# A change to a kernel

A Trainium2 kernel in raw Bass. Each change is traced through the code before it is run; then its result is given, and at the end why.

## The inputs

The reference program's inputs, by name, type and shape:

~~~text
L0_attn_x: float32 [4, 1024, 256]
L0_attn_miu_x: float32 [1, 1, 256]
L0_attn_lam: float32 [5, 1, 1, 256]
L0_attn_A: float32 [256, 160]
L0_attn_Bp: float32 [5, 32, 256]
L0_attn_td_miu: float32 [1, 1, 256]
L0_attn_tdA: float32 [256, 64]
L0_attn_tdB: float32 [64, 256]
L0_attn_u: float32 [4, 64]
L0_attn_Wk: float32 [256, 256]
L0_attn_Wv: float32 [256, 256]
L0_attn_Wr: float32 [256, 256]
L0_attn_Wo: float32 [256, 256]
L0_attn_Wg1: float32 [256, 160]
L0_attn_Wg2: float32 [160, 256]
L0_attn_gamma: float32 [256]
L0_attn_beta: float32 [256]
L0_ffn_Wr: float32 [256, 8]
L0_ffn_br: float32 [8]
L0_ffn_W1: float32 [8, 256, 512]
L0_ffn_b1: float32 [8, 512]
L0_ffn_W2: float32 [8, 512, 256]
L0_ffn_b2: float32 [8, 256]
~~~

## The kernel

This version passes the check below. Parts that the changes do not touch are left out, as marked.

~~~python
from contextlib import ExitStack
import numpy as np
import concourse.bass as bass
from concourse import mybir
F32 = mybir.dt.float32
F32R = mybir.dt.float32r
I32 = mybir.dt.int32
U32 = mybir.dt.uint32
ALU = mybir.AluOpType
ACT = mybir.ActivationFunctionType
AX = mybir.AxisListType
P = 128
NB, T, C = 4, 1024, 256
TOK = NB * T
CC = C // P
HEAD = 64
H2 = P // HEAD
NT = TOK // P
NCH = T // P
HID, E = 512, 8
HC = HID // P
LORA, NS = 32, 5
GR = NS * LORA
TDR = 64
GROUPS = CC * H2
EPS_LN = 1e-5
EPS_GN = 1e-5 * GROUPS
LEAF = 32
LEVELS = [0, 1, 2, 4, 8, 16]
UB = NB // 2
UN = UB * P
NU = 2 * NCH
FT = (TOK + E * (P - 1)) // P
FPT = FT // (NCH - 1)
MX, TDM, UU, LAM = [CC * n for n in range(4)]
NVEC = LAM + CC * NS
IDN, TRI, ONE = 0, P, 2 * P
NCONST = 3 * P
RANK8 = 0
TILE_AT = RANK8 + E * NT
TILE_NO = TILE_AT + E * NT
IOTA = TILE_NO + FT * (E - 1)
ROW = IOTA + P
SPARE = ROW + NT
NROUTE = SPARE + FT
CODES = NS * TOK
COLS = CC * UN
CHUNK_TOT = sum(COLS // B for B in (1, 2, 4, 8, 16, 32, 64))
NLEV = len(LEVELS)
NPAIR = NLEV + 2
LSTEP = 512 // (CC * UB)
NGROW = 7
NJ = 2 * NB
TC5 = NS * P
CSN, CRN = 64, 64
def seq(u, c):
    return 2 * c + u
def nth(u, c, n):
    return 2 * n + u + 1 if c == 0 else 5 * seq(u, c) + n + 1
def program(nc, io):
    with ExitStack() as ctx:
        def sb(name, shape, dt=F32):
            return ctx.enter_context(nc.sbuf_tensor(name, shape, dt))
# ... lines 64 to 70 left out
        wk, wr, wv, wo = (sb(n, [P, CC, C]) for n in ("wk", "wr", "wv", "wo"))
        wg1 = sb("wg1", [P, CC, GR])
        wg2 = sb("wg2", [P, 2, C])
        vec = sb("vec", [P, NVEC])
        gab = sb("gab", [P, 2, C])
# ... lines 76 to 78 left out
        S = sb("S", [P, 2, UB * CC, P])
# ... lines 80 to 83 left out
        dst_row = sb("dst_row", [P, FT], I32)
        spare = sb("spare", [P, FT])
        prob = sb("prob", [P, NT])
        expert = sb("expert", [1, FT], I32)
        small = sb("small", [P, 96])
        cd = sb("cd", [P, 2, NS, UN])
        mix = sb("mix", [P, 3, CC, UB, P])
        ba = sb("ba", [P, CC, UB, P])
        R = sb("R", [P, 2, CC, UB, P])
        K = sb("K", [P, 2, CC, UB, P])
        D = sb("D", [P, 2, 2 * CC * UN])
        V = sb("V", [P, 2, UB, C])
        tg = sb("tg", [P, 2, 2, UN])
        tw = sb("tw", [TDR, UN])
        AT = sb("AT", [P, 2, H2, CC, UB, P])
        AP_ = sb("AP_", [P, H2, CC, UB, LEAF])
        Ku = sb("Ku", [P, CC, UB, P])
        sq = sb("sq", [P, UB, C])
        yn = sb("yn", [P, UB, C])
        z = sb("z", [P, UB, C])
        Kt, zT = yn, sq
        res = sb("res", [P, 2, UB, C])
        xs = sb("xs", [P, 2, C])
        xsT = sb("xsT", [P, CC, P])
        hs = sb("hs", [P, HID])
# ... lines 109 to 113 left out
        PS = [ctx.enter_context(nc.psum_tensor(f"PS{n}", [P, 512], F32)) for n in range(4)]
        YB = ctx.enter_context(nc.psum_tensor("YB", [P, 1024], F32))
        G = PS[0:2]
        FA, FB = PS[2], PS[3]
        LL = ctx.enter_context(nc.psum_tensor("LL", [P, 1024], F32))
        L = [LL[:, 0:512], LL[:, 512:1024]]
        pairs = LL[:, :].rearrange("p (g n) -> p g n", n=LSTEP)
        Y, BB = YB[:, 0:512], YB[:, 512:1024]
        xn_d = nc.dram_tensor("xn_d", [1 + TOK, C], F32, kind="Internal").ap()
        ys_d = nc.dram_tensor("ys_d", [1 + TOK + FT * P, C], F32, kind="Internal").ap()
        cdh_d = nc.dram_tensor("cdh_d", [LORA, CODES], F32, kind="Internal").ap()
        cdl_d = nc.dram_tensor("cdl_d", [LORA, CODES], F32, kind="Internal").ap()
        at_d = nc.dram_tensor("at_d", [TOK, C], F32, kind="Internal").ap()
        s = {n: ctx.enter_context(nc.semaphore("s_" + n)) for n in (
# ... lines 128 to 130 left out
            "cr0 cr1 "
            "ba mm m x tA tw tB d km k vm v rm r gm tg "
            "ku lev a gr big spread "
            "kT kt y sq S_dec sm S_new gg va gv gy yg ym yb z zt zc om res0 res1 o st0 st1 "
            "xs0 xs1 b20 b21 fxt fx fhm fhc fht fh fym fy ys0 ys1 "
            "fg0 fg1 fg2 fg3 fa0 fa1 fa2 fa3 fs fl out").split()}
        def cvec(col, cc):
            return vec[:, col + cc:col + cc + 1]
        def flat(a):
            return a.rearrange("p b n -> p (b n)")
        def flat4(a):
            return a.rearrange("p c b n -> p (c b n)")
        def heads(a):
            return a.rearrange("p (g i) -> p g i", i=HEAD)
        def bcast(a, n):
            return a.rearrange("p (g o) -> p g o", o=1).broadcast_to([a.shape[0], a.shape[1], n])
        ident = con[:, IDN:IDN + P]
        aT = AT[:, 0].rearrange("p h c b n -> p (h c b n)")
        aT1 = AT[:, 1].rearrange("p h c b n -> p (h c b n)")
        rout = aT1[:, 0:NROUTE]
        xall = w1[:, 0:NT * C].rearrange("p (n c) -> p n c", n=NT)
        xxb = [D[:, u, :].rearrange("p (c n) -> p c n", c=CC) for u in range(2)]
        xtok = w2[:, 0:NT * C].rearrange("p (n c) -> p n c", n=NT)
        codes_f = [t[:, :, :, :, :].rearrange("p u c b n -> p (u c b n)")[:, 0:TC5] for t in (R, K)]
        cdf = cd[:, :, :, :].rearrange("p u s n -> p (u s n)")
        codes_h = [cdf[:, 2 * u * TC5:(2 * u + 1) * TC5] for u in range(2)]
        codes_l = [cdf[:, (2 * u + 1) * TC5:(2 * u + 2) * TC5] for u in range(2)]
        lgs = hs[:, 0:NT * E]
        wA = tg[:, 0, :, :].rearrange("p r n -> p (r n)")[:, 0:CC * GR].rearrange("p (c n) -> p c n", c=CC)
        wrt = hs[:, 256:256 + CC * E].rearrange("p (c n) -> p c n", c=CC)
        braw = mix[:, :, :, :, :].rearrange("p s c b n -> p (s c b n)")[:, 0:NS * C].rearrange("p (s n) -> p s n", s=NS)
        mhalf = small[:, 59:60]
        omx = small[:, 56:58]
        xdr = io["x"].rearrange("(j t p) c -> j p t c", j=NJ, t=4)
        xres = io["x"].rearrange("(u b k p) c -> k u p b c", u=2, b=UB, k=NCH)
        aout = at_d.rearrange("(u b k p) c -> k u p b c", u=2, b=UB, k=NCH)
        adr = at_d.rearrange("(b k p) c -> b p k c", b=NB, p=P)
        odr = io["out"].rearrange("(b k p) c -> b p k c", b=NB, p=P)
        xkr = xn_d[1:1 + TOK, :].rearrange("(j t p) c -> j p t c", j=NJ, t=4)
        ysr = ys_d[1:1 + TOK, :].rearrange("(b k p) c -> b p k c", b=NB, p=P)
        at_row = w1[:, 0:NT * P].rearrange("p (t n) -> p t n", n=P)
# ... lines 172 to 174 left out
        def xrow(j, shift):
            return xnT[:, :, j // 2, 512 * (j % 2) + shift:512 * (j % 2) + shift + 512]
        def moments_of(j):
            h = j % 2
            return (small[:, 64 * h:64 * h + 24].rearrange("p (t k) -> p t k", t=4),
                    small[:, 24 + 12 * h:32 + 12 * h].rearrange("p (t k) -> p t k", t=4),
                    small[:, 32 + 12 * h:36 + 12 * h], small[:, 88 + 4 * h:92 + 4 * h])
        def pair_of(j):
            return G if j % 2 == 0 else [FA, FB]
        def kept(d, j, t):
            return d[:, TC5 * (4 * j + t):TC5 * (4 * j + t + 1)]
        def xunit(u, c, shift):
            return xnT[:, :, UB * u:UB * (u + 1), c * P + shift:c * P + shift + P]
        def mixture(u, c, n):
            if (u, c) == (1, 0):
                return (yn, z, sq)[n % 3][:, :, :].rearrange("p b n -> p (b n)").rearrange("p (c b n) -> p c b n", c=CC, b=UB)
            return mix[:, n % 3, :, :, :]
        def mixed_in(u, c, n, cc):
            return mixture(u, c, n)[:, cc, :, :].rearrange("p b n -> p (b n)")
        def steps(u, c):
            if (u, c) == (1, 0):
                return xs[:, :, :].rearrange("p t c -> p (t c)").rearrange("p (c b n) -> p c b n", c=CC, b=UB)
            return ba[:, :, :, :]
        def totals(u, B):
            at = 0 if B == 1 else sum(COLS // b for b in (1, 2, 4, 8, 16, 32, 64) if b < B)
            return D[:, u, at:at + COLS // B]
        USE = {n: i for i, n in enumerate(("m0", "m1", "tw", "m2", "d", "k", "m3", "v", "m4", "r", "tg"))}
        def bank(u, c, name):
            return [FA, FB][USE[name] % 2] if (u, c) == (1, 0) else G[(USE[name] + u) % 2]
        def setup_done(eng):
            eng.wait_ge(s["sc"], NJ)
            eng.wait_ge(s["hm"], NJ)
            eng.wait_ge(s["h"], NJ)
            eng.wait_ge(s["hi"], NJ)
            eng.wait_ge(s["lo"], NJ)
            eng.wait_ge(s["ls"], 1)
        def tensor_program(pe):
# ... lines 212 to 222 left out
            def ln_logits(j):
                pe.wait_ge(s["tc"], j + 1)
                for t in range(4):
                    n = 4 * j + t
                    for cc in range(CC):
                        i1 = pe.matmul(L[0][:, n * E:(n + 1) * E], xrow(j, 1)[:, cc, t * P:(t + 1) * P], wrt[:, cc, :], start=(cc == 0), stop=(cc == 1))
                i1.then_inc(s["lg"])
# ... lines 230 to 239 left out
            def counts():
                oh = flat(res[:, 0, :, :])[:, 256:512]
                pe.wait_ge(s["step"], 8)
                pe.matmul(FA[:, 0:NT * E], con[:, TRI:TRI + P], oh, start=True, stop=True)
                pe.matmul(FB[:, 0:NT * E], con[:, ONE:ONE + P], oh, start=True, stop=True).then_inc(s["cnt"])
            def rows_of_tiles(g):
                pe.wait_ge(s["slot"], 6)
                pe.wait_ge(s["ohp"], g + 1)
                for t in range(8 * g, 8 * g + 8):
                    i1 = pe.matmul(Y[:, 0:FT], at_row[:, t, :], at_tile[:, t, :], start=(t == 0), stop=(t == NT - 1))
                if g == 3:
                    i1.then_inc(s["inv"])
            def mixed(u, c, n):
                q = seq(u, c)
                if n == 0:
                    pe.wait_ge(s[f"cr{u}"], CRN * (c + 1))
                    if q > 1:
                        pe.wait_ge(s["r"], q)
                    elif q:
                        pe.wait_ge(s["step"], 9)
                elif n == 1:
                    if q > 1:
                        pe.wait_ge(s["tg"], q)
                elif n == 2:
                    pe.wait_ge(s["m"], nth(u, c, 1))
                elif n == 3:
                    pe.wait_ge(s["d"], q + 1)
                else:
                    pe.wait_ge(s["m"], nth(u, c, 3))
                bk = bank(u, c, f"m{n}")
                for cc in range(CC):
                    i1 = pe.matmul(bk[:, cc * UN:(cc + 1) * UN], bst[:, n, cc * P:(cc + 1) * P], cd[:, u, n, :].bitcast(F32R), start=True, stop=True)
                i1.then_inc(s["mm"])
            def decay_down(u, c):
                q = seq(u, c)
                pe.wait_ge(s["x"], nth(u, c, 0))
                pe.wait_ge(s["m"], nth(u, c, 0))
                bk = bank(u, c, "tw")
                for cc in range(CC):
                    i1 = pe.matmul(bk[0:TDR, 0:UN], tdA[:, cc, :], mixed_in(u, c, 0, cc), start=(cc == 0), stop=(cc == 1))
                i1.then_inc(s["tA"])
            def decay_up(u, c):
                q = seq(u, c)
                pe.wait_ge(s["tw"], q + 1)
                bk = bank(u, c, "d")
                for cc in range(CC):
                    i1 = pe.matmul(bk[:, cc * UN:(cc + 1) * UN], tdB[:, cc * P:(cc + 1) * P], tw[:, :], start=True, stop=True)
                i1.then_inc(s["tB"])
            def project(u, c, name, w, n):
                for co in range(CC):
                    for cc in range(CC):
                        i1 = pe.matmul(bank(u, c, name)[:, co * UN:(co + 1) * UN], w[:, cc, co * P:(co + 1) * P], mixed_in(u, c, n, cc), start=(cc == 0), stop=(cc == 1))
                return i1
            def key(u, c):
                q = seq(u, c)
                pe.wait_ge(s["x"], nth(u, c, 1))
                pe.wait_ge(s["m"], nth(u, c, 2))
                project(u, c, "k", wk, 1).then_inc(s["km"])
            def value(u, c):
                q = seq(u, c)
                pe.wait_ge(s["x"], nth(u, c, 2))
                pe.wait_ge(s["k"], q + 1)
                bk = bank(u, c, "v")
                for b in range(UB):
                    for cc in range(CC):
                        i1 = pe.matmul(bk[:, b * C:(b + 1) * C], mixture(u, c, 2)[:, cc, b, :], wv[:, cc, :], start=(cc == 0), stop=(cc == 1))
                i1.then_inc(s["vm"])
            def receptance(u, c):
                q = seq(u, c)
                pe.wait_ge(s["x"], nth(u, c, 3))
                pe.wait_ge(s["v"], q + 1)
                project(u, c, "r", wr, 3).then_inc(s["rm"])
            def gate_down(u, c):
                q = seq(u, c)
                pe.wait_ge(s["x"], nth(u, c, 4))
                pe.wait_ge(s["m"], nth(u, c, 4))
                bk = bank(u, c, "tg")
                for k, (m0, m1) in enumerate(((0, P), (P, GR))):
                    for cc in range(CC):
                        i1 = pe.matmul(bk[0:m1 - m0, k * UN:(k + 1) * UN], wg1[:, cc, m0:m1], mixed_in(u, c, 4, cc), start=(cc == 0), stop=(cc == 1))
                i1.then_inc(s["gm"])
            def level(u, c, li):
                q = seq(u, c)
                if li == 0:
                    pe.wait_ge(s["ku"], q + 1)
                    pe.wait_ge(s["r"], q + 1)
                    if q:
                        pe.wait_ge(s["big"], 2 * q)
                else:
                    pe.wait_ge(s["a"], NLEV * q + li)
                    if li > 1:
                        pe.wait_ge(s["gr"], NGROW * q + li - 1)
                keys = Ku if li == 0 else K[:, u]
                for cc in range(CC):
                    for b in range(UB):
                        for k in range(P // LEAF):
                            at = slice(LEAF * k, LEAF * (k + 1))
                            for h in range(H2):
                                rows = slice(HEAD * h, HEAD * (h + 1))
                                now = R[rows, u, cc, b, at]
                                if li:
                                    B = LEVELS[li]
                                    now = now.rearrange("p (n h t) -> p n h t", h=2, t=B)[:, :, 1, :]
                                i1 = pe.matmul(pairs[at, (h * CC + cc) * UB + b, 0:LEAF if li == 0 else LEAF // 2], keys[rows, cc, b, at], now,
                                               start=True, stop=True, tile_position=(HEAD * h, LEAF * k))
                i1.then_inc(s["lev"])
            def block(u, c, B):
# ... lines 347 to 361 left out
            def key_back(u, c):
                q = seq(u, c)
                pe.wait_ge(s["gr"], NGROW * (q + 1))
                if q:
                    pe.wait_ge(s["o"], q)
                for b in range(UB):
                    for cc in range(CC):
                        i1 = pe.transpose(BB[:, b * C + cc * P:b * C + (cc + 1) * P], K[:, u, cc, b, :], ident)
                i1.then_inc(s["kT"])
            def read_out(u, c, b):
# ... lines 372 to 381 left out
                for cc in range(CC):
                    at = b * C + cc * P
                    pe.matmul(Y[:, at:at + P], R[:, u, cc, b, :], S[:, u, b * CC + cc, :], start=True, stop=False)
                    for h in range(H2):
                        i1 = pe.matmul(Y[:, at + HEAD * h:at + HEAD * (h + 1)], AT[:, u, h, cc, b, :],
                                       V[:, u, b, cc * P + h * HEAD:cc * P + (h + 1) * HEAD], start=False, stop=(h == H2 - 1))
                if b == UB - 1:
                    i1.then_inc(s["y"])
            def state(u, c):
                pe.wait_ge(s["kt"], seq(u, c) + 1)
                for b in range(UB):
                    for cc in range(CC):
                        for h in range(H2):
                            g = b * CC + cc
                            i1 = pe.matmul(BB[HEAD * h:HEAD * (h + 1), g * HEAD:(g + 1) * HEAD],
                                           Kt[:, b, cc * P + HEAD * h:cc * P + HEAD * (h + 1)], V[:, u, b, cc * P + h * HEAD:cc * P + (h + 1) * HEAD],
                                           start=True, stop=True, tile_position=(0, HEAD * h))
                i1.then_inc(s["sm"])
            def gate_up(u, c):
                q = seq(u, c)
                pe.wait_ge(s["tg"], q + 1)
                pe.wait_ge(s["S_new"], q + 1)
                for b in range(UB):
                    pe.matmul(BB[:, b * C:(b + 1) * C], tg[:, u, 0, b * P:(b + 1) * P], wg2[:, 0, :], start=True, stop=False)
                    i1 = pe.matmul(BB[:, b * C:(b + 1) * C], tg[0:GR - P, u, 1, b * P:(b + 1) * P], wg2[0:GR - P, 1, :], start=False, stop=True)
                i1.then_inc(s["gg"])
            def gated_back(u, c):
                pe.wait_ge(s["z"], seq(u, c) + 1)
                for b in range(UB):
                    for cc in range(CC):
                        i1 = pe.transpose(Y[:, b * C + cc * P:b * C + (cc + 1) * P], z[:, b, cc * P:(cc + 1) * P], ident)
                i1.then_inc(s["zt"])
            def output(u, c):
                pe.wait_ge(s["zc"], seq(u, c) + 1)
                for b in range(UB):
                    for cc in range(CC):
                        i1 = pe.matmul(BB[:, b * C:(b + 1) * C], zT[:, b, cc * P:(cc + 1) * P], wo[:, cc, :], start=(cc == 0), stop=(cc == 1))
                i1.then_inc(s["om"])
            number = {}
            def tokens(f):
                pe.wait_ge(s[f"xs{f % 2}"], 16 * (f // 2 + 1))
                if f == 0:
                    pe.wait_ge(s["ex"], 1)
                    pe.wait_ge(s["r"], 2)
                    pe.wait_ge(s["tg"], 2)
                else:
                    pe.wait_ge(s["fh"], f)
                for cc in range(CC):
                    i1 = pe.transpose(FA[:, cc * P:(cc + 1) * P], xs[:, f % 2, cc * P:(cc + 1) * P], ident)
                i1.then_inc(s["fxt"])
                number[f] = pe.value_load(expert[0:1, f:f + 1], min_val=0, max_val=E - 1)
            def hidden(f):
                pe.wait_ge(s["fx"], f + 1)
                if f:
                    pe.wait_ge(s["fy"], f)
                else:
                    pe.wait_ge(s["ew1"], 144)
                for cc in range(CC):
                    i1 = pe.matmul(FB[:, :], xsT[:, cc, :], w1[:, bass.ds(number[f] * (CC * HID) + cc * HID, HID)], start=(cc == 0), stop=(cc == 1))
                i1.then_inc(s["fhm"])
            def hidden_back(f):
                pe.wait_ge(s["fhc"], f + 1)
                for k in range(HC):
                    i1 = pe.transpose(FA[:, k * P:(k + 1) * P], hs[:, k * P:(k + 1) * P], ident)
                i1.then_inc(s["fht"])
            def down(f):
                pe.wait_ge(s["fh"], f + 1)
                if f == 0:
                    pe.wait_ge(s["ew2"], 128)
                for k in range(HC):
                    i1 = pe.matmul(FB[:, 0:C], hsT[:, k, :], w2[:, bass.ds(number[f] * (HC * C) + k * C, C)], start=(k == 0), stop=(k == HC - 1))
                i1.then_inc(s["fym"])
            for j in range(NJ + 1):
                if j < NJ:
                    ln_transpose(j)
                if j:
                    ln_logits(j - 1)
                    ln_codes(j - 1)
            counts()
            setup_done(pe)
            pe.wait_ge(s["bst"], 1)
            pe.wait_ge(s["w"], 192)
            mixed(0, 0, 0)
            mixed(1, 0, 0)
            mixed(0, 0, 1)
            mixed(1, 0, 1)
            decay_down(0, 0)
            decay_down(1, 0)
            mixed(0, 0, 2)
            decay_up(0, 0)
            rows_of_tiles(0)
            mixed(1, 0, 2)
            decay_up(1, 0)
            key(0, 0)
# ... lines 476 to 612 left out
        def vector_program(dve):
# ... lines 614 to 627 left out
            def normalise(j):
                st, mv, rs, nm = moments_of(j)
                dve.wait_ge(s["rs"], j + 1)
                dve.scalar_tensor_tensor(nm, mv[:, :, 0], -1.0, rs, ALU.mult, ALU.mult).then_inc(s["nm"])
                for t in (2, 3):
                    i1 = dve.tensor_scalar(xtok[:, 4 * j + t, :], xall[:, 4 * j + t, :], mv[:, t, 0:1], rs[:, t:t + 1], ALU.subtract, ALU.mult)
                i1.then_inc(s["xnd"])
            def shifted(j):
                dve.wait_ge(s["tc"], j + 1)
                dve.wait_ge(s["sc"], j + 1)
                for cc in range(CC):
                    i1 = dve.scalar_tensor_tensor(xxb[j % 2][:, cc, :], xrow(j, 0)[:, cc, :], cvec(MX, cc), xxb[j % 2][:, cc, :], ALU.mult, ALU.add)
                i1.then_inc(s["xx"])
            def low_codes(j):
                dve.wait_ge(s["hi"], j + 1)
                if j > 1:
                    dve.wait_ge(s[f"cl{j % 2}"], CSN * (j // 2))
                dve.tensor_tensor(codes_l[j % 2].bitcast(F32R), codes_f[j % 2], codes_h[j % 2], ALU.subtract).then_inc(s["lo"])
            def logits():
                dve.wait_ge(s["lg"], NJ)
                dve.tensor_tensor(Lg, L[0][:, 0:NT * E].rearrange("p (t e) -> p t e", e=E),
                                  brr[:, :].rearrange("p (o e) -> p o e", o=1).broadcast_to([P, NT, E]), ALU.add).then_inc(s["ls"])
            def weights():
                dve.wait_ge(s["c2"], 80)
                dve.tensor_copy(bst[:, :, :], braw).then_inc(s["step"])
                dve.wait_ge(s["step"], 1)
                at = slice(2 * LORA, 4 * LORA)
                dve.tensor_tensor(bst[at, :, :], braw[at, :, :], bst[at, :, :].bitcast(F32), ALU.subtract).then_inc(s["bst"])
            def centred():
                mwv = small[:, 48:56]
                wv3 = wv[:, :, :].rearrange("p c (h i) -> p (c h) i", i=HEAD)
                dve.wait_ge(s["w"], 192)
                dve.tensor_reduce(mwv, wv3, AX.X, ALU.add).then_inc(s["step"])
                dve.wait_ge(s["step"], 2)
                dve.tensor_scalar(mwv, mwv, 1.0 / HEAD, None, ALU.mult).then_inc(s["step"])
                dve.wait_ge(s["step"], 3)
                dve.tensor_tensor(wv3, wv3, bcast(mwv, HEAD), ALU.subtract).then_inc(s["wvc"])
            def area(n):
                return flat(res[:, n // 2, :, :])[:, 256 * (n % 2):256 * (n % 2) + 256].rearrange("p (t e) -> p t e", e=E)
            ex, oh, pre, tot = (area(n) for n in range(4))
            Lg = lgs.rearrange("p (t e) -> p t e", e=E)
            m1 = small[:, 0:NT]
            tl, en = small[:, 32:40], small[:, 40:48]
            rank8 = rout[:, RANK8:RANK8 + NT * E].rearrange("p (t e) -> p t e", e=E)
            def step(n, i1):
                i1.then_inc(s["step"])
                dve.wait_ge(s["step"], n)
            def probabilities():
                dve.wait_ge(s["ls"], 1)
                step(4, dve.tensor_reduce(m1, Lg, AX.X, ALU.max))
                dve.tensor_tensor(ex, Lg, bcast(m1, E), ALU.subtract).then_inc(s["step"])
                dve.wait_ge(s["exp"], 1)
                step(6, dve.tensor_reduce(m1, ex, AX.X, ALU.add))
                dve.reciprocal(m1, m1).then_inc(s["step"])
                dve.wait_ge(s["step"], 7)
                dve.tensor_tensor(ex, ex, bcast(m1, E), ALU.mult).then_inc(s["ve"])
                dve.wait_ge(s["ve"], NJ + 1)
                dve.tensor_reduce(prob[:, :], ex, AX.X, ALU.max).then_inc(s["ve"])
# ... lines 686 to 690 left out
                dve.wait_ge(s["ve"], NJ + 4)
                dve.tensor_reduce(m1, oh, AX.X, ALU.max).then_inc(s["ve"])
                dve.wait_ge(s["ve"], NJ + 5)
                dve.tensor_tensor(oh, rank8, bcast(m1, E), ALU.is_equal).then_inc(s["step"])
            def totals_of_tiles():
                dve.wait_ge(s["cnt"], 1)
                dve.tensor_copy(pre, FA[:, 0:NT * E].rearrange("p (t e) -> p t e", e=E))
                step(9, dve.tensor_copy(tot, FB[:, 0:NT * E].rearrange("p (t e) -> p t e", e=E)))
                for e in range(E):
                    i1 = dve.tensor_tensor_scan(ex[:, :, e], tot[:, :, e], tot[:, :, e], 0.0, ALU.add, ALU.bypass)
                step(10, i1)
            def tiles_of_experts():
                cnt = ex[:, NT - 1, :]
                cmp = lgs.rearrange("p (e j) -> p e j", e=E)
                tile_at = rout[:, TILE_AT:TILE_AT + E * NT].rearrange("p (e j) -> p e j", e=E)
                step(11, dve.tensor_tensor(cmp, bcast(cnt, NT), tile_at, ALU.is_gt))
                step(12, dve.tensor_reduce(tl, cmp, AX.X, ALU.add))
                step(13, dve.tensor_tensor_scan(en, tl, tl, 0.0, ALU.add, ALU.bypass))
                step(14, dve.tensor_tensor(tl, en, tl, ALU.subtract))
                step(15, dve.tensor_scalar(tl, tl, float(P), None, ALU.mult))
            def places():
                step(16, dve.tensor_tensor(pre, pre, ex, ALU.add))
                step(17, dve.tensor_tensor(pre, pre, tot, ALU.subtract))
                step(18, dve.tensor_tensor(pre, pre, tl.rearrange("p (o e) -> p o e", o=1).broadcast_to([P, NT, E]), ALU.add))
            def slots():
                step(19, dve.tensor_tensor(pre, pre, oh, ALU.mult))
                step(20, dve.tensor_reduce(m1, pre, AX.X, ALU.add))
                dve.tensor_copy(slot[:, :], m1).then_inc(s["slot"])
            def places_of_tiles():
                dve.wait_ge(s["slot"], 1)
# ... lines 721 to 730 left out
            def at_rows(g):
                iota = rout[:, IOTA:IOTA + P].rearrange("p (o n) -> p o n", o=1).broadcast_to([P, 8, P])
                dve.tensor_tensor(at_row[:, 8 * g:8 * g + 8, :], iota, bcast(placef[:, 1, 8 * g:8 * g + 8], P), ALU.is_equal).then_inc(s["ohp"])
            def rows_of_tiles():
                dve.wait_ge(s["inv"], 1)
                dve.tensor_copy(src_row[:, :], Y[:, 0:FT]).then_inc(s["srow"])
                dve.scalar_tensor_tensor(spare[:, :], Y[:, 0:FT], 0.0, rout[:, SPARE:SPARE + FT], ALU.is_equal, ALU.mult).then_inc(s["drow"])
                dve.wait_ge(s["drow"], 1)
                dve.tensor_tensor(dst_row[:, :], spare[:, :], Y[:, 0:FT], ALU.add).then_inc(s["drow"])
            def experts_of_tiles():
                tno = rout[0:1, TILE_NO:TILE_NO + FT * (E - 1)].rearrange("p (j e) -> p j e", e=E - 1)
                w2c = flat(res[0:1, 1, :, :])[:, 0:FT * (E - 1)].rearrange("p (j e) -> p j e", e=E - 1)
                ef = small[0:1, 0:FT]
                dve.wait_ge(s["slot"], 1)
                step(21, dve.tensor_tensor(w2c, tno, en[0:1, 0:E - 1].rearrange("p (o e) -> p o e", o=1).broadcast_to([1, FT, E - 1]), ALU.is_ge))
                step(22, dve.tensor_reduce(ef, w2c, AX.X, ALU.add))
                dve.tensor_copy(expert[:, :], ef).then_inc(s["ex"])
            def difference(u, c):
                q = seq(u, c)
                dve.tensor_tensor(steps(u, c), xunit(u, c, 0), xunit(u, c, 1), ALU.subtract).then_inc(s["ba"])
            def mixed(u, c, n):
                q = seq(u, c)
                dve.wait_ge(s["mm"], nth(u, c, n))
                dve.wait_ge(s["ba"], q + 1)
                if n == 0:
                    if q > 1:
                        dve.wait_ge(s["rm"], q)
                elif n == 1:
                    if q > 1:
                        dve.wait_ge(s["gm"], q)
                elif n == 2:
                    if q > 1:
                        dve.wait_ge(s["vm"], q)
                elif n == 3:
                    dve.wait_ge(s["tA"], q + 1)
                else:
                    dve.wait_ge(s["km"], q + 1)
                bk = bank(u, c, f"m{n}")
                for cc in range(CC):
                    i1 = dve.scalar_tensor_tensor(
                        mixed_in(u, c, n, cc), bk[:, cc * UN:(cc + 1) * UN], cvec(LAM + CC * n, cc),
                        steps(u, c)[:, cc, :, :].rearrange("p b n -> p (b n)"), ALU.add, ALU.mult)
                i1.then_inc(s["m"])
            def added(u, c, n):
                dve.wait_ge(s["m"], nth(u, c, n))
                buf = mixture(u, c, n)
                dve.tensor_tensor(buf, buf, xunit(u, c, 1), ALU.add).then_inc(s["x"])
            def key(u, c):
                q = seq(u, c)
                dve.wait_ge(s["km"], q + 1)
                dve.wait_ge(s["d"], q + 1)
                if q > 1:
                    dve.wait_ge(s["kT"], q - 1)
                dve.scalar_tensor_tensor(flat4(K[:, u]), D[:, u, 0:COLS], 1.0, bank(u, c, "k")[:, :], ALU.min, ALU.mult).then_inc(s["k"])
            def level(u, c, li):
                q = seq(u, c)
                dve.wait_ge(s["lev"], NPAIR * q + li + 1)
                if li:
                    dve.wait_ge(s["a"], NLEV * q + li)
                elif q:
                    dve.wait_ge(s["spread"], q)
                to = AP_[:, :, :, :, :].rearrange("p h c b n -> p (h c b) n")
                if li == 0:
                    m = msk[:, 0:1, :].broadcast_to([P, GROUPS * UB, LEAF])
                    dve.copy_predicated(to, m, pairs[:, :, 0:LEAF]).then_inc(s["a"])
                else:
                    B = LEVELS[li]
                    n = LEAF // (2 * B)
                    to = to.rearrange("p g (n h t) -> p g n h t", h=2, t=B)[:, :, :, 1, :]
                    m = msk[:, li, 0:LEAF // 2].rearrange("p (o n t) -> p o n t", o=1, t=B).broadcast_to([P, GROUPS * UB, n, B])
                    dve.copy_predicated(to, m, pairs[:, :, 0:LEAF // 2].rearrange("p g (n t) -> p g n t", t=B)).then_inc(s["a"])
# ... lines 802 to 818 left out
            def levels(u, c, *of):
                for li in of:
                    level(u, c, li)
                    if li:
                        grow(u, c, LEVELS[li], li - 1)
# ... lines 824 to 834 left out
            def add_state(u, c):
                q = seq(u, c)
                dve.wait_ge(s["sm"], q + 1)
                dve.wait_ge(s["S_dec"], q + 1)
                for h in range(H2):
                    rows = slice(HEAD * h, HEAD * (h + 1))
                    Sh = S[rows, u, :, HEAD * h:HEAD * (h + 1)]
                    i1 = dve.tensor_tensor(Sh, Sh, heads(BB[rows, 0:UB * CC * HEAD]), ALU.add)
                i1.then_inc(s["S_new"])
            def variance(u, c):
                q = seq(u, c)
                dve.wait_ge(s["sq"], q + 1)
                dve.tensor_reduce(gv, heads(flat(sq)), AX.X, ALU.add).then_inc(s["va"])
                dve.wait_ge(s["va"], q + 1)
                dve.tensor_scalar(gv, gv, 1.0 / HEAD, EPS_GN, ALU.mult, ALU.add).then_inc(s["gv"])
            def normed(u, c):
                q = seq(u, c)
                dve.wait_ge(s["gy"], q + 1)
                dve.wait_ge(s["sm"], q + 1)
                dve.tensor_tensor(heads(flat(yn)), heads(Y[:, :]), bcast(gy, HEAD), ALU.mult).then_inc(s["yg"])
            def affine(u, c):
                q = seq(u, c)
                dve.wait_ge(s["yg"], q + 1)
                dve.tensor_tensor(yn[:, :, :], yn[:, :, :], gab[:, 0:1, :].broadcast_to([P, UB, C]), ALU.mult).then_inc(s["ym"])
                dve.wait_ge(s["ym"], q + 1)
                dve.tensor_tensor(yn[:, :, :], yn[:, :, :], gab[:, 1:2, :].broadcast_to([P, UB, C]), ALU.add).then_inc(s["yb"])
            def gated(u, c):
                q = seq(u, c)
                dve.wait_ge(s["gg"], q + 1)
                dve.wait_ge(s["yb"], q + 1)
                dve.tensor_tensor(flat(z), flat(yn), BB[:, :], ALU.mult).then_inc(s["z"])
            def out(u, c):
                dve.wait_ge(s["om"], seq(u, c) + 1)
                dve.wait_ge(s[f"res{u}"], 16 * (c + 1))
                r2 = flat(res[:, u, :, :])
                dve.tensor_tensor(r2, r2, BB[:, :], ALU.add).then_inc(s["o"])
            def expert_out(f):
                dve.wait_ge(s["fym"], f + 1)
                dve.wait_ge(s[f"b2{f % 2}"], 16 * (f // 2 + 1))
                if f > 1:
                    dve.wait_ge(s[f"ys{f % 2}"], 16 * (f // 2))
                dve.tensor_tensor(ys[:, f % 2, :], FB[:, 0:C], b2t[:, f % 2, :], ALU.add).then_inc(s["fy"])
            def sums(b, ks):
                dve.wait_ge(s[f"fa{b}"], 16)
                dve.wait_ge(s[f"fg{b}"], 16)
                for k in ks:
                    n = b * NCH + k
                    i1 = dve.scalar_tensor_tensor(fa[:, b, k, :], fg[:, b, k, :], prob[:, n:n + 1], fa[:, b, k, :], ALU.mult, ALU.add)
                return i1
# ... lines 884 to 1044 left out
        def scalar_program(act):
            def normalise(j):
                st, mv, rs, nm = moments_of(j)
                act.wait_ge(s["nm"], j + 1)
                for t in range(2):
                    i1 = act.activation(xtok[:, 4 * j + t, :], xall[:, 4 * j + t, :], ACT.Identity, bias=nm[:, t:t + 1], scale=rs[:, t:t + 1])
                i1.then_inc(s["xna"])
# ... lines 1052 to 1061 left out
            def codes(j):
                act.wait_ge(s["hm"], j + 1)
                if j > 1:
                    act.wait_ge(s["lo"], j - 1)
                act.activation(codes_f[j % 2].rearrange("p (t g) -> p t g", g=NS), YB[:, 0:TC5].rearrange("p (g t) -> p t g", g=NS), ACT.Tanh).then_inc(s["h"])
                act.wait_ge(s["h"], j + 1)
                if j > 1:
                    act.wait_ge(s[f"ch{j % 2}"], CSN * (j // 2))
                act.activation(codes_h[j % 2].bitcast(F32R), codes_f[j % 2], ACT.Copy).then_inc(s["hi"])
            def exponentials():
                ex = flat(res[:, 0, :, :])[:, 0:256]
                act.wait_ge(s["step"], 5)
                act.activation(ex, ex, ACT.Exp).then_inc(s["exp"])
            def decay_down(u, c):
                q = seq(u, c)
                act.wait_ge(s["tA"], q + 1)
                if q:
                    act.wait_ge(s["tB"], q)
                act.activation(tw[:, :], bank(u, c, "tw")[0:TDR, 0:UN], ACT.Tanh).then_inc(s["tw"])
            def decay(u, c):
                q = seq(u, c)
                act.wait_ge(s["tB"], q + 1)
                if q > 1:
                    act.wait_ge(s["gr"], NGROW * (q - 2) + 1)
                for cc in range(CC):
                    i1 = act.activation(D[:, u, cc * UN:(cc + 1) * UN], bank(u, c, "d")[:, cc * UN:(cc + 1) * UN], ACT.Exp, bias=cvec(TDM, cc))
                i1.then_inc(s["d"])
            def value(u, c):
                q = seq(u, c)
                act.wait_ge(s["vm"], q + 1)
                if q > 1:
                    act.wait_ge(s["sm"], q - 1)
                act.activation(flat(V[:, u, :, :]), bank(u, c, "v")[:, :], ACT.Copy).then_inc(s["v"])
            def receptance(u, c):
                q = seq(u, c)
                act.wait_ge(s["rm"], q + 1)
                if q > 1:
                    act.wait_ge(s["y"], q - 1)
                act.activation(flat4(R[:, u]), bank(u, c, "r")[:, :], ACT.Copy).then_inc(s["r"])
            def gate_down(u, c):
                q = seq(u, c)
                act.wait_ge(s["gm"], q + 1)
                if q > 1:
                    act.wait_ge(s["gg"], q - 1)
                for k, rows in enumerate((P, GR - P)):
                    i1 = act.activation(tg[0:rows, u, k, :], bank(u, c, "tg")[0:rows, k * UN:(k + 1) * UN], ACT.Tanh)
                i1.then_inc(s["tg"])
            def bonus(u, c):
                q = seq(u, c)
                act.wait_ge(s["k"], q + 1)
                if q:
                    act.wait_ge(s["lev"], NPAIR * (q - 1) + 1)
                for cc in range(CC):
                    i1 = act.activation(Ku[:, cc, :, :].rearrange("p b n -> p (b n)"), K[:, u, cc, :, :].rearrange("p b n -> p (b n)"),
                                        ACT.Copy, scale=cvec(UU, cc))
                i1.then_inc(s["ku"])
            def block(u, c, B):
                q = seq(u, c)
                act.wait_ge(s["lev"], NPAIR * q + NLEV + (1 if B == 32 else 2))
                if q > 1:
                    act.wait_ge(s["y"], q - 1)
                for s0 in range(0, P, 2 * B):
                    i1 = act.activation(AT[s0:s0 + B, u, :, :, :, s0 + B:s0 + 2 * B].rearrange("p h c b n -> p (h c b) n"),
                                        pairs[s0:s0 + B, :, 0:B], ACT.Copy)
                i1.then_inc(s["big"])
            def spread(u, c):
                act.wait_ge(s["a"], NLEV * (seq(u, c) + 1))
                for k in range(P // LEAF):
                    at = slice(LEAF * k, LEAF * (k + 1))
                    i1 = act.activation(AT[at, u, :, :, :, at].rearrange("p h c b n -> p (h c b) n"),
                                        AP_[at, :, :, :, :].rearrange("p h c b n -> p (h c b) n"), ACT.Copy)
                i1.then_inc(s["spread"])
            def key_back(u, c):
                q = seq(u, c)
                act.wait_ge(s["kT"], q + 1)
                if q:
                    act.wait_ge(s["z"], q)
                else:
                    act.wait_ge(s["gm"], 2)
                act.activation(flat(Kt), BB[:, :], ACT.Copy).then_inc(s["kt"])
            def squares(u, c):
                q = seq(u, c)
                act.wait_ge(s["y"], q + 1)
                if q:
                    act.wait_ge(s["om"], q)
                act.activation(flat(sq), Y[:, :], ACT.Square).then_inc(s["sq"])
            def gated_back(u, c):
                act.wait_ge(s["zt"], seq(u, c) + 1)
                act.activation(flat(zT), Y[:, :], ACT.Copy).then_inc(s["zc"])
            number = {}
            def tokens(f):
                act.wait_ge(s["fxt"], f + 1)
                if f:
                    act.wait_ge(s["fhm"], f)
                act.activation(xsT[:, :, :].rearrange("p c n -> p (c n)"), FA[:, 0:C], ACT.Copy).then_inc(s["fx"])
                number[f] = act.value_load(expert[0:1, f:f + 1], min_val=0, max_val=E - 1)
            def hidden(f):
                act.wait_ge(s["fhm"], f + 1)
                if f:
                    act.wait_ge(s["fht"], f)
                act.activation(hs[:, :], FB[:, :], ACT.Copy).then_inc(s["fhc"])
            def rectified(f):
                act.wait_ge(s["fht"], f + 1)
                if f:
                    act.wait_ge(s["fym"], f)
                for k in range(HC):
                    i1 = act.activation(hsT[:, k, :], FA[:, k * P:(k + 1) * P], ACT.Relu, bias=b1c[:, bass.ds(number[f] * HC + k, 1)])
                i1.then_inc(s["fh"])
            for dst, src in ((con[:, :], io["con"]), (vec[:, :], io["vec"]), (brr[:, :], io["br"].partition_broadcast(P)),
                             (wrt, io["Wr"].rearrange("(c p) n -> p c n", p=P)),
                             (wA, io["A"].rearrange("(c p) n -> p c n", p=P))):
                act.dma_start(dst, src).then_inc(s["c1"], 16)
            for q in range(4):
                act.dma_start(braw[LORA * q:LORA * (q + 1), :, :], io["Bp"].rearrange("s r c -> r s c")).then_inc(s["c2"], 16)
            act.dma_start(rout, io["rout"]).then_inc(s["c2"], 16)
            act.wait_ge(s["c1"], 80)
            act.wait_ge(s["omx"], 1)
            for j in range(NJ + 2):
                if j < NJ:
                    normalise(j)
                if j > 1:
                    codes(j - 2)
                if j < NJ:
                    columns(j)
            j = NJ - 1
            act.wait_ge(s["hi"], NJ)
            for t in range(4):
                act.dma_start(kept(cdh_d, j, t), codes_h[j % 2][LORA * t:LORA * (t + 1), :]).then_inc(s[f"ch{j % 2}"], 16)
            setup_done(act)
            exponentials()
            act.wait_ge(s["w"], 192)
            decay_down(0, 0)
            decay_down(1, 0)
            decay(0, 0)
            decay(1, 0)
            bonus(0, 0)
            act.wait_ge(s["bst"], 1)
            value(0, 0)
            receptance(0, 0)
            value(1, 0)
            receptance(1, 0)
            gate_down(0, 0)
            gate_down(1, 0)
# ... lines 1205 to 1276 left out
            def inverse_deviation(j):
                rs = moments_of(j)[2]
                pool.wait_ge(s["ve"], j + 1)
                pool.tensor_tensor(rs, rs, mhalf[:, 0:1].broadcast_to([P, 4]), ALU.pow).then_inc(s["rs"])
            def difference(u, c):
                pool.wait_ge(s["m"], nth(u, c, 0) - 1)
                pool.tensor_tensor(ba[:, :, :, :], xunit(u, c, 0), xunit(u, c, 1), ALU.subtract).then_inc(s["ba"])
            def deviation(u, c):
                pool.wait_ge(s["gv"], seq(u, c) + 1)
                pool.tensor_tensor(gy, gv, mhalf[:, 0:1].broadcast_to([P, UB * GROUPS]), ALU.pow).then_inc(s["gy"])
            def tokens(f):
                if f == 0:
                    pool.wait_ge(s["srow"], 1)
                    pool.wait_ge(s["xk"], 16 * (NJ + 1))
                if f > 1:
                    pool.wait_ge(s["fxt"], f - 1)
                else:
                    pool.wait_ge(s["m"], nth(1, 0, 4))
                pool.indirect_dma_start(xs[:, f % 2, :], None, xn_d, bass.IndirectOffsetOnAxis(src_row[:, f:f + 1], 0)).then_inc(s[f"xs{f % 2}"], 16)
            def expert_rows(f):
                if f == 0:
                    pool.wait_ge(s["drow"], 2)
                pool.wait_ge(s["fy"], f + 1)
                pool.indirect_dma_start(ys_d, bass.IndirectOffsetOnAxis(dst_row[:, f:f + 1], 0), ys[:, f % 2, :], None).then_inc(s[f"ys{f % 2}"], 16)
            def affine(u, c):
                q = seq(u, c)
                pool.wait_ge(s["yg"], q + 1)
                pool.tensor_tensor(yn[:, :, :], yn[:, :, :], gab[:, 0:1, :].broadcast_to([P, UB, C]), ALU.mult).then_inc(s["ym"])
                pool.wait_ge(s["ym"], q + 1)
                pool.tensor_tensor(yn[:, :, :], yn[:, :, :], gab[:, 1:2, :].broadcast_to([P, UB, C]), ALU.add).then_inc(s["yb"])
# ... lines 1307 to 1350 left out
        def sync_program(sp):
            def load(j):
                sp.dma_start(xall[:, 4 * j:4 * j + 4, :], xdr[j, :, :, :]).then_inc(s[f"x{j}"], 16)
            def keep_codes(j):
                if j < NJ - 1:
                    sp.wait_ge(s["hi"], j + 1)
                    for t in range(4):
                        sp.dma_start(kept(cdh_d, j, t), codes_h[j % 2][LORA * t:LORA * (t + 1), :]).then_inc(s[f"ch{j % 2}"], 16)
                sp.wait_ge(s["lo"], j + 1)
                for t in range(4):
                    sp.dma_start(kept(cdl_d, j, t), codes_l[j % 2][LORA * t:LORA * (t + 1), :]).then_inc(s[f"cl{j % 2}"], 16)
            def codes(u, c):
                q = seq(u, c)
                if c:
                    sp.wait_ge(s["mm"], nth(u, c - 1, 4))
                for k in range(4):
                    src = (cdl_d if k % 2 else cdh_d).rearrange("r (s b t) -> r s b t", s=NS, b=NB)
                    sp.dma_start(cd[LORA * k:LORA * (k + 1), u, :, :].rearrange("r s (b n) -> r s b n", b=UB),
                                 src[:, :, UB * u:UB * (u + 1), c * P:(c + 1) * P]).then_inc(s[f"cr{u}"], 16)
            def rows(u, c):
                if c:
                    sp.wait_ge(s[f"st{u}"], 16 * c)
                sp.dma_start(res[:, u, :, :], xres[c, u, :, :, :]).then_inc(s[f"res{u}"], 16)
            def store(u, c):
                sp.wait_ge(s["o"], seq(u, c) + 1)
                sp.dma_start(aout[c, u, :, :, :], res[:, u, :, :]).then_inc(s[f"st{u}"], 16)
            def bias(f):
                if f > 1:
                    sp.wait_ge(s["fy"], f - 1)
                e = sp.value_load(expert[0:1, f:f + 1], min_val=0, max_val=E - 1)
                sp.dma_start(b2t[:, f % 2, :], io["b2"][bass.ds(e * C, C)].partition_broadcast(P)).then_inc(s[f"b2{f % 2}"], 16)
            sp.wait_ge(s["z_pool"], 2)
            for j in range(NJ):
                load(j)
            for dst, src in (
                    (tdA[:, :, :], io["tdA"].rearrange("(c p) n -> p c n", p=P)), (tdB[:, :], io["tdB"]),
                    (wk[:, :, :], io["WkT"].rearrange("(c p) n -> p c n", p=P)),
                    (wv[:, :, :], io["WvT"].rearrange("(c p) n -> p c n", p=P)),
                    (wr[:, :, :], io["WrT"].rearrange("(c p) n -> p c n", p=P)),
                    (wg1[:, :, :], io["Wg1"].rearrange("(c p) n -> p c n", p=P)),
                    (wo[:, :, :], io["WoT"].rearrange("(c p) n -> p c n", p=P)),
                    (wg2[:, 0, :], io["Wg2"][0:P, :]), (wg2[0:GR - P, 1, :], io["Wg2"][P:GR, :]),
                    (gab[:, 0, :], io["gamma"].partition_broadcast(P)), (gab[:, 1, :], io["beta"].partition_broadcast(P)),
                    (msk[:, :, :], io["msk"])):
                sp.dma_start(dst, src).then_inc(s["w"], 16)
            sp.dma_start(xn_d[0:1, :], hsT[0:1, 0:CC, :]).then_inc(s["xk"], 16)
            for j in range(NJ):
                sp.wait_ge(s["xna"], j + 1)
                sp.wait_ge(s["xnd"], j + 1)
                sp.dma_start(xkr[j, :, :, :], xtok[:, 4 * j:4 * j + 4, :]).then_inc(s["xk"], 16)
                keep_codes(j)
            for u in range(2):
                sp.wait_ge(s[f"ch{u}"], CSN * NB)
                sp.wait_ge(s[f"cl{u}"], CSN * NB)
            codes(0, 0)
            codes(1, 0)
            sp.dma_start(b1c[:, :], io["b1c"]).then_inc(s["ew1"], 16)
            sp.wait_ge(s["xk"], 16 * (NJ + 1))
            sp.wait_ge(s["tr"], NJ)
            for e in range(E):
                sp.dma_start(w2[:, e * HC * C:(e + 1) * HC * C].rearrange("p (c n) -> p c n", c=HC),
                             io["W2"][e].rearrange("(c p) n -> p c n", p=P)).then_inc(s["ew2"], 16)
            sp.wait_ge(s["inv"], 1)
            for e in range(E):
                sp.dma_start(w1[:, e * CC * HID:(e + 1) * CC * HID].rearrange("p (c n) -> p c n", c=CC),
                             io["W1"][e].rearrange("(c p) n -> p c n", p=P)).then_inc(s["ew1"], 16)
            codes(0, 1)
            sp.wait_ge(s["ex"], 1)
            for c in range(NCH - 1):
                f = FPT * c
                rows(0, c)
                bias(f)
                bias(f + 1)
# ... lines 1424 to 1461 left out
def constants():
# ... lines 1463 to 1468 left out
    rout[:, RANK8:RANK8 + NT * E] = np.tile(E - np.arange(E), NT)
    rout[:, TILE_AT:TILE_AT + E * NT] = np.tile(P * np.arange(NT), E)
# ... lines 1471 to 1477 left out
        at = (s == t) if B == 0 else (s // (2 * B) == t // (2 * B)) & (s % (2 * B) < B) & (t % (2 * B) >= B)
        msk[:, n, 0:LEAF if B == 0 else LEAF // 2] = at if B == 0 else at.reshape(P, -1, 2, B)[:, :, 1].reshape(P, LEAF // 2)
    return con, rout, msk
def kernel(**inp):
# ... lines 1482 to 1497 left out
    io = {k: nc.dram_tensor(f"in_{k}", v.shape, mybir.dt.from_np(v.dtype), kind="ExternalInput").ap()
          for k, v in arrays.items()}
    io["out"] = nc.dram_tensor("out", (TOK, C), F32, kind="ExternalOutput").ap()
# ... lines 1501 to 1504 left out
~~~

## The check

Each version is built for the chip and then run in the instruction-level simulator with its race detector on. The run must end, and the outputs must be finite and agree with the reference within bounds. A version can fail by a data race, a semaphore race, a deadlock, NaN or inf, wrong values, a read of memory that it has not written, or a refusal by the build. The simulator fills memory that was never written with NaN and refuses most reads of bytes that still belong to an earlier tile. The race detector takes semaphore waits and drains, with what follows from them, as order. Queue order serves between TensorE's matmuls and transposes, except in the row-tile case below; on another engine it does not order a compute instruction's write after an earlier compute instruction's read, whatever the distance. It also counts as data races, when nothing orders them, two engines on one PSUM bank and 32-partition quadrant, reads included; two matmuls from different row tiles of one tiling mode into one bank and quadrant; and two Pool instructions in which different Q7 cores both read or both write the same 16 partitions, the cores being counted from each operand's start partition. A wait on an engine's compute instruction covers its earlier compute instructions. Most reads of SBUF or PSUM bytes last written under another tensor's name are refused, padding included.

## Change 1, to the kernel above

~~~diff
--- before.py
+++ after.py
@@ -29,6 +29,7 @@
 LEVELS = [0, 1, 2, 4, 8, 16]
 UB = NB // 2
 UN = UB * P
+QT = UN // 4
 NU = 2 * NCH
 FT = (TOK + E * (P - 1)) // P
 FPT = FT // (NCH - 1)
@@ -93,7 +94,7 @@
         K = sb("K", [P, 2, CC, UB, P])
         D = sb("D", [P, 2, 2 * CC * UN])
         V = sb("V", [P, 2, UB, C])
-        tg = sb("tg", [P, 2, 2, UN])
+        tg = sb("tg", [P, 2, UN + QT])
         tw = sb("tw", [TDR, UN])
         AT = sb("AT", [P, 2, H2, CC, UB, P])
         AP_ = sb("AP_", [P, H2, CC, UB, LEAF])
@@ -156,7 +157,7 @@
         codes_h = [cdf[:, 2 * u * TC5:(2 * u + 1) * TC5] for u in range(2)]
         codes_l = [cdf[:, (2 * u + 1) * TC5:(2 * u + 2) * TC5] for u in range(2)]
         lgs = hs[:, 0:NT * E]
-        wA = tg[:, 0, :, :].rearrange("p r n -> p (r n)")[:, 0:CC * GR].rearrange("p (c n) -> p c n", c=CC)
+        wA = tg[:, 0, 0:CC * GR].rearrange("p (c n) -> p c n", c=CC)
         wrt = hs[:, 256:256 + CC * E].rearrange("p (c n) -> p c n", c=CC)
         braw = mix[:, :, :, :, :].rearrange("p s c b n -> p (s c b n)")[:, 0:NS * C].rearrange("p (s n) -> p s n", s=NS)
         mhalf = small[:, 59:60]
@@ -314,9 +315,12 @@
                 pe.wait_ge(s["x"], nth(u, c, 4))
                 pe.wait_ge(s["m"], nth(u, c, 4))
                 bk = bank(u, c, "tg")
-                for k, (m0, m1) in enumerate(((0, P), (P, GR))):
-                    for cc in range(CC):
-                        i1 = pe.matmul(bk[0:m1 - m0, k * UN:(k + 1) * UN], wg1[:, cc, m0:m1], mixed_in(u, c, 4, cc), start=(cc == 0), stop=(cc == 1))
+                for cc in range(CC):
+                    pe.matmul(bk[:, 0:UN], wg1[:, cc, 0:P], mixed_in(u, c, 4, cc), start=(cc == 0), stop=(cc == 1))
+                for cc in range(CC):
+                    for g in range(4):
+                        i1 = pe.matmul(bk[LORA * g:LORA * (g + 1), UN:UN + QT], wg1[:, cc, P:GR], mixed_in(u, c, 4, cc)[:, QT * g:QT * (g + 1)],
+                                       start=(cc == 0), stop=(cc == 1), tile_position=(0, LORA * g))
                 i1.then_inc(s["gm"])
             def level(u, c, li):
                 q = seq(u, c)
@@ -402,8 +406,11 @@
                 pe.wait_ge(s["tg"], q + 1)
                 pe.wait_ge(s["S_new"], q + 1)
                 for b in range(UB):
-                    pe.matmul(BB[:, b * C:(b + 1) * C], tg[:, u, 0, b * P:(b + 1) * P], wg2[:, 0, :], start=True, stop=False)
-                    i1 = pe.matmul(BB[:, b * C:(b + 1) * C], tg[0:GR - P, u, 1, b * P:(b + 1) * P], wg2[0:GR - P, 1, :], start=False, stop=True)
+                    pe.matmul(BB[:, b * C:(b + 1) * C], tg[:, u, b * P:(b + 1) * P], wg2[:, 0, :], start=(b == 0), stop=False)
+                for g in range(4):
+                    b, at = g // 2, slice(QT * (g % 2), QT * (g % 2 + 1))
+                    i1 = pe.matmul(BB[at, b * C:(b + 1) * C], tg[LORA * g:LORA * (g + 1), u, UN:UN + QT], wg2[LORA * g:LORA * (g + 1), 1, :],
+                                   start=False, stop=True, tile_position=(LORA * g, QT * (g % 2)))
                 i1.then_inc(s["gg"])
             def gated_back(u, c):
                 pe.wait_ge(s["z"], seq(u, c) + 1)
@@ -460,7 +467,7 @@
             counts()
             setup_done(pe)
             pe.wait_ge(s["bst"], 1)
-            pe.wait_ge(s["w"], 192)
+            pe.wait_ge(s["w"], 240)
             mixed(0, 0, 0)
             mixed(1, 0, 0)
             mixed(0, 0, 1)
@@ -656,7 +663,7 @@
             def centred():
                 mwv = small[:, 48:56]
                 wv3 = wv[:, :, :].rearrange("p c (h i) -> p (c h) i", i=HEAD)
-                dve.wait_ge(s["w"], 192)
+                dve.wait_ge(s["w"], 240)
                 dve.tensor_reduce(mwv, wv3, AX.X, ALU.add).then_inc(s["step"])
                 dve.wait_ge(s["step"], 2)
                 dve.tensor_scalar(mwv, mwv, 1.0 / HEAD, None, ALU.mult).then_inc(s["step"])
@@ -1103,9 +1110,7 @@
                 act.wait_ge(s["gm"], q + 1)
                 if q > 1:
                     act.wait_ge(s["gg"], q - 1)
-                for k, rows in enumerate((P, GR - P)):
-                    i1 = act.activation(tg[0:rows, u, k, :], bank(u, c, "tg")[0:rows, k * UN:(k + 1) * UN], ACT.Tanh)
-                i1.then_inc(s["tg"])
+                act.activation(tg[:, u, :], bank(u, c, "tg")[:, 0:UN + QT], ACT.Tanh).then_inc(s["tg"])
             def bonus(u, c):
                 q = seq(u, c)
                 act.wait_ge(s["k"], q + 1)
@@ -1189,7 +1194,7 @@
                 act.dma_start(kept(cdh_d, j, t), codes_h[j % 2][LORA * t:LORA * (t + 1), :]).then_inc(s[f"ch{j % 2}"], 16)
             setup_done(act)
             exponentials()
-            act.wait_ge(s["w"], 192)
+            act.wait_ge(s["w"], 240)
             decay_down(0, 0)
             decay_down(1, 0)
             decay(0, 0)
@@ -1389,7 +1394,7 @@
                     (wr[:, :, :], io["WrT"].rearrange("(c p) n -> p c n", p=P)),
                     (wg1[:, :, :], io["Wg1"].rearrange("(c p) n -> p c n", p=P)),
                     (wo[:, :, :], io["WoT"].rearrange("(c p) n -> p c n", p=P)),
-                    (wg2[:, 0, :], io["Wg2"][0:P, :]), (wg2[0:GR - P, 1, :], io["Wg2"][P:GR, :]),
+                    (wg2[:, 0, :], io["Wg2"][0:P, :]), *((wg2[LORA * g:LORA * (g + 1), 1, :], io["Wg2"][P:GR, :]) for g in range(4)),
                     (gab[:, 0, :], io["gamma"].partition_broadcast(P)), (gab[:, 1, :], io["beta"].partition_broadcast(P)),
                     (msk[:, :, :], io["msk"])):
                 sp.dma_start(dst, src).then_inc(s["w"], 16)
~~~

### Trace

1. The hunks, in order.
- Constant `QT = UN // 4` = 64, with UN = 256.
- `tg` goes from [P, 2, 2, 256] to [P, 2, 320].
- `wA` becomes `tg[:, 0, 0:320]`.
- PE `gate_down`: the low-rank tail (32 columns of `wg1`) goes to four column tiles, bank partitions 32g..32g+31, columns 256:320; semaphore `gm`.
- PE `gate_up`: two full matmuls with `start=(b == 0)`, then four tiled matmuls into `BB`; semaphore `gg`.
- PE, DVE and ACT waits on `w`: 192 becomes 240.
- ACT `gate_down`: one Tanh of [128, 320]; semaphore `tg`.
- SP: the load of `wg2[.., 1, :]` is made four times, at partitions 32g.

2. Count of `w`. The list held tdA, tdB, wk, wv, wr, wg1, wo, two of wg2, two of gab and msk: 12 DMAs, 192. Now it has 15, and 15 * 16 = 240. The three printed waits all say 240, the full total. Whether an unprinted wait on `w` exists (gpsimd_program is partly left out) cannot be seen.

3. Size and alias of `tg`. `wA` needs CC * GR = 2 * 160 = 320 columns, exactly `tg[:, 0, :]`. Slot u = 1 starts at 320, so `wA` does not reach it. The tensor shrinks by 1536 bytes per partition. The first Tanh into slot 0 waits on `gm`, whose matmul comes on the PE queue after `setup_done`, with `hm` and `lg` work long finished. The body of `ln_codes`, which reads `wA`, is left out, but its place is in the loop before `setup_done`.

4. PE `gate_down`, written bits. Is a partial sum lost? The two matmuls into `bk[:, 0:256]` finish their group first (cc = 0 start, cc = 1 stop). Then cc = 0, g = 0 starts on quadrant 0, clearing that quadrant's bits in the bank, not its data; g = 1, 2, 3 do the same on quadrants 1, 2, 3. At cc = 1, `start=False` adds to each quadrant's own columns 256:320, whose bits are set. The four open groups are in different quadrants, which the Trainium skill's PSUM page calls independent. All use row position 0 with K = 128, so no second row tile is involved. M = 32, output partition 32g and tile column 32g agree.

5. ACT `gate_down`. It reads `bank[:, 0:320]`: columns 0:256 on 128 partitions from the first group, 256:320 on 4 * 32 = 128 partitions from the tiles. Nothing read is unwritten. The wait on `gm` at q + 1 sits on the last matmul and covers the earlier ones. For q > 1 the wait on `gg` at q - 1 protects the old `tg[:, u]`: q = 2 (u = 0) waits for `gg` 1, the reader of q = 0.

6. Index meaning in `gate_up`. Tile g holds tokens 64g..64g+63 of the 256 in (b, n) order. g = 0: b 0, tokens 0..63; g = 1: b 0, 64..127; g = 2: b 1, 0..63; g = 3: b 1, 64..127. The code's `b = g // 2` and `at = slice(64 * (g % 2), ...)` match. `wg2[32g:32g+32, 1, :]` is the replicated weight, loaded before PE passes `w` 240. Operand starts at 32g and outputs at 0 or 64 agree with `tile_position=(32g, 64 * (g % 2))`. The arithmetic is right.

7. Accumulation bits in `BB`. b = 0 with start clears the whole bank on all four quadrants and writes columns 0:256. b = 1 without start finds clear bits in 256:512 and overwrites. All bits are then set, and the four tiled matmuls add. The question whether b = 1 lands on old sums left by `state` closes on `start=(b == 0)`, since that clear covers the full 2 KiB.

8. Row tiles in `gate_up`. `BB = YB[:, 512:1024]` is 512 fp32 = 2 KiB, exactly one bank, with both b halves inside it. The tiled matmuls are:
- g = 0: row tile 0, column 0, `BB[0:64, 0:256]`
- g = 1: row tile 32, column 64, `BB[64:128, 0:256]`
- g = 2: row tile 64, column 0, `BB[0:64, 256:512]`
- g = 3: row tile 96, column 64, `BB[64:128, 256:512]`

Are g = 0 and g = 2 ordered? Both have K = 32 and M = 64, so they share a tiling mode; both write quadrants 0 and 1 of the same bank from row tiles 0 and 64. Between them stands only g = 1, with no wait. The PSUM page of the Trainium skill says different row tiles may not access one PSUM bank at once, that software must order them, and that such pairs raised a collision. Disjoint columns do not help, as the conflict is by bank and quadrant. The pair g = 1, g = 3 does the same on quadrants 2 and 3. Queue order does not serve across row tiles under the check.

9. Does another structure in the kernel escape this? `level` uses row tiles 0 and 64, but indexes `pairs` by `(h * CC + cc) * UB + b` with LSTEP = 128: h = 0 covers columns 0..511 of `LL`, h = 1 covers 512..1023. Each row tile has its own bank. `state` uses row position 0 only. The new `gate_up` has no such split.

10. Neighbours. `gate_up` waits on `S_new`, so DVE has finished reading `BB` from `state`. DVE `gated` waits on `gg`, attached to g = 3. That orders the reader, not the four writers among themselves. The 32 by 64 tile shape is not one seen elsewhere in the printed code; its start positions agree with its operands, so a refusal is possible but nothing printed points to it.

11. Weighing. Values, bits, counts and shapes come out right. The fault is the unordered pair g = 0 and g = 2 into one bank and quadrant from different row tiles, met at the first `gate_up(0, 0)` on every schedule. A build refusal of the tile shape, or an unseen wait left at `w` 192, ranks behind it. The forecast is a data race reported on `BB`.

Verdict before the run: it fails with a data race (chance of passing: 7 in 100).

### Result

The version failed with a data race.

~~~text
PsumBankConflict: PSUM bank conflict (core 0): PE WRITE(YB) and the earlier PE WRITE(YB) both use PSUM bank 5, partitions 0-31, and nothing orders them: the earlier instruction is PE instruction #961 and engine PE is only synchronized with PE instructions through #920. PSUM collision: two Tensor Engine matmuls from different row tiles (stationary operands at SBUF partitions 0 and 64, tiling mode 32x64) write the same PSUM bank quadrant (partitions 0-63 and 0-63) without ordering. The PE array runs different row tiles of one tiling mode concurrently; on trn2 this is NRT error 1004 (PSUM_COLLISION) at 4 or more fp32 columns per matmul and silently wrong sums at 1-2 columns.
Prior Instruction I-1218 :  PE Matmult out=[dt.float32@YB_set+512:[[1024, 64], [1, 256]]] in=[dt.float32@wg2_set+256:[[512, 32], [1, 256]], dt.float32@tg_set+256:[[640, 32], [1, 64]]] start_tensor_calc=False stop_tensor_calc=True tile_size=(32, 64) tile_position=(0, 0) 
Current Instruction I-1220 :  PE Matmult out=[dt.float32@YB_set+768:[[1024, 64], [1, 256]]] in=[dt.float32@wg2_set+33024:[[512, 32], [1, 256]], dt.float32@tg_set+41216:[[640, 32], [1, 64]]] start_tensor_calc=False stop_tensor_calc=True tile_size=(32, 64) tile_position=(64, 0) 
~~~

## Trying a fix

Step 8 already finds this fault. I-1218 is g = 0 on `BB[0:64, 0:256]` from row tile 0, and I-1220 is g = 2 on `BB[0:64, 256:512]` from row tile 64, both in PSUM bank 5. The repair must give each quadrant a single row tile, so `gate_down` has to regroup the tokens too.

~~~diff
--- before.py
+++ after.py
@@ -320,5 +320,5 @@
                 for cc in range(CC):
                     for g in range(4):
-                        i1 = pe.matmul(bk[LORA * g:LORA * (g + 1), UN:UN + QT], wg1[:, cc, P:GR], mixed_in(u, c, 4, cc)[:, QT * g:QT * (g + 1)],
+                        i1 = pe.matmul(bk[LORA * g:LORA * (g + 1), UN:UN + QT], wg1[:, cc, P:GR], mixture(u, c, 4)[:, cc, :, LORA * g:LORA * (g + 1)],
                                        start=(cc == 0), stop=(cc == 1), tile_position=(0, LORA * g))
                 i1.then_inc(s["gm"])
@@ -409,7 +409,8 @@
                     pe.matmul(BB[:, b * C:(b + 1) * C], tg[:, u, b * P:(b + 1) * P], wg2[:, 0, :], start=(b == 0), stop=False)
                 for g in range(4):
-                    b, at = g // 2, slice(QT * (g % 2), QT * (g % 2 + 1))
-                    i1 = pe.matmul(BB[at, b * C:(b + 1) * C], tg[LORA * g:LORA * (g + 1), u, UN:UN + QT], wg2[LORA * g:LORA * (g + 1), 1, :],
-                                   start=False, stop=True, tile_position=(LORA * g, QT * (g % 2)))
+                    at = slice(LORA * g, LORA * (g + 1))
+                    for b in range(UB):
+                        i1 = pe.matmul(BB[at, b * C:(b + 1) * C], tg[at, u, UN + LORA * b:UN + LORA * (b + 1)], wg2[at, 1, :],
+                                       start=False, stop=True, tile_position=(LORA * g, LORA * g))
                 i1.then_inc(s["gg"])
             def gated_back(u, c):
~~~

Group g now holds tokens 32g to 32g+31 of both b, 64 columns as before, so row tile 32g alone adds into quadrant g of `BB`, and queue order serves its two matmuls. `start=(b == 0)` leaves the bits set for the adds. New risks are the strided moving operand, for which `level` is a precedent, and the 32x32 tiles at row 96. An unprinted wait left at `w` 192 could also show. None outweighs the cure. Chance of passing: 87 in 100.

The patched version stopped with an error in the simulator.

~~~text
RuntimeError: I-1219: start=False matmul into YB outside an open accumulation group in that PSUM bank (none started, already stopped, or the data belongs to another group): missing start=True?
~~~

### A second try, on top of the first

The row-tile fault is no longer reported; the first try fell short on the stop flags, which it copied. The run now stops at I-1219, where `gate_up` issues g = 0, b = 1. One matmul earlier, g = 0, b = 0 carried `stop=True` on quadrant 0 of the same bank, so it ended the group that the full matmul with `start=(b == 0)` had opened there, and `start=False` then found none open. The group goes by quadrant: in `gate_down`, g = 0 stops at cc = 1 and g = 1 still adds, and that ran. Change 1 set `stop=True` on all four tiles although g = 0 and g = 2 shared quadrants. Only a quadrant's last matmul, b = UB - 1, may stop; a new start would lose the sums.

~~~diff
--- before.py
+++ after.py
@@ -412,5 +412,5 @@
                     for b in range(UB):
                         i1 = pe.matmul(BB[at, b * C:(b + 1) * C], tg[at, u, UN + LORA * b:UN + LORA * (b + 1)], wg2[at, 1, :],
-                                       start=False, stop=True, tile_position=(LORA * g, LORA * g))
+                                       start=False, stop=(b == UB - 1), tile_position=(LORA * g, LORA * g))
                 i1.then_inc(s["gg"])
             def gated_back(u, c):
~~~

Each quadrant now sees the full matmul that starts, the full one for b = 1, then tile b = 0 without stop and tile b = 1 with it, so no add comes after a stop and all four quadrants are closed before `gg`. The bits and sums are untouched. Risks left are an unprinted wait on `w` at 192 and whatever lies past `gate_up(0, 0)`, which no run has reached. Chance of passing: 86 in 100.

The patched version passed the check.

The last run confirms that the two patches together pass; the first alone did not, the second was not run alone, and the patched version was not run on a chip. The run of the first patch stopped at g = 0, before a second row tile wrote `BB`, so only the last run shows that the row-tile fault is gone. A single row tile per quadrant is one repair, not the only one as the first try has it: a wait that orders g = 2 after g = 0 and g = 3 after g = 1 would also meet that rule. The first patch cures the row-tile fault: each quadrant of `BB` gets its tiled matmuls from one row tile, with no wait added. It gives up the 32 by 64 tiles, for eight tiled matmuls in place of four. The tail stays packed, the single Tanh stays, and no printed wait changed.

## Why change 1 failed

The rule that decides is in the message and on the Trainium skill's PSUM page: different row tiles of one tiling mode must not write one bank and quadrant unordered. By the same arithmetic g = 1 and g = 3 clashed on partitions 64-127. In the passing kernel the short matmul of `gate_up` read only `tg[0:GR - P, ...]`, which is row tile 0, so `gate_up` had no second row tile.

The second fault has its own rule in the simulator: in this kernel a matmul with `start=False` needs an accumulation group still open in its bank and quadrant. Before the change each b opened its group with `start=True` and stopped it on its last matmul. On a chip the stop flag has no observable effect, as the PSUM page measures, so that refusal belongs to the simulator. The second patch changes only that flag and so only meets the simulator's rule; the first patch removes the fault that a chip would meet.

The first fault does harm a chip: the message gives error 1004 at 4 or more fp32 columns per matmul, and here there are 256.

The trace in hindsight. Step 8 decided the first fault and holds. The second fault was missed: step 7 followed the written bits through `BB`, and step 11 called values and bits right, but neither asked where `stop=True` ended a group before its quadrant had its last add.

Step 10's doubt about the tile shape is settled for the build: the message shows `tile_size=(32, 64)` running in the simulator. Step 11's unseen wait on `w` rested on left-out lines; the patched version keeps the 240 waits and passes. The g = 1 and g = 3 clash has no run of its own, and the patched version no longer has it.

To carry over. When a small-K matmul is split over row tiles, list for each tile its row position, bank, output quadrants and start and stop flags. Two different row tiles of one tiling mode in one bank and quadrant need an order between them even at disjoint columns, while one row tile per quadrant needs none. Under the simulator, set stop only on the last matmul of each quadrant's group.
